# A change to a kernel

A Trainium2 kernel in raw Bass. Each change is traced through the code before it is run; then its result is given, and at the end why.

## The inputs

From the reference program:

~~~python
kernel_name = 'mk_prb_d2_jaxref_r8_2366e5'
~~~

The reference program's inputs, by name, type and shape:

~~~text
L0_attn_x: float32 [2, 1024, 128]
L0_attn_in_proj_w: float32 [512, 128]
L0_attn_A_log: float32 [256, 16]
L0_attn_B_mat: float32 [256, 16]
L0_attn_C_mat: float32 [256, 16]
L0_attn_out_proj_w: float32 [128, 256]
L0_attn_ln_w: float32 [128]
L0_attn_ln_b: float32 [128]
L0_ffn_gate_w: float32 [128, 8]
L0_ffn_sh_gate: float32 [128, 256]
L0_ffn_sh_up: float32 [128, 256]
L0_ffn_sh_down: float32 [256, 128]
L0_ffn_rt_gate: float32 [8, 128, 256]
L0_ffn_rt_up: float32 [8, 128, 256]
L0_ffn_rt_down: float32 [8, 256, 128]
L1_attn_Wq: float32 [128, 128]
L1_attn_bq: float32 [128]
L1_attn_Wk: float32 [128, 128]
L1_attn_bk: float32 [128]
L1_attn_Wv: float32 [128, 128]
L1_attn_bv: float32 [128]
L1_attn_Wp: float32 [128, 128]
L1_attn_bp: float32 [128]
L1_attn_bias_table: float32 [249, 16]
L1_attn_temperature: float32 [1]
L1_ffn_gate_w: float32 [64, 128]
L1_ffn_gate_bias: float32 [64]
L1_ffn_Wg: float32 [64, 88, 128]
L1_ffn_Wu: float32 [64, 88, 128]
L1_ffn_Wd: float32 [64, 128, 88]
L1_ffn_Sg: float32 [176, 128]
L1_ffn_Su: float32 [176, 128]
L1_ffn_Sd: float32 [128, 176]
~~~

## The kernel

This version passes the check below. Parts that the changes do not touch are left out, as marked.

~~~python
import concourse.bass as bass
from concourse import mybir
from contextlib import ExitStack
import numpy as np
F32 = mybir.dt.float32
BF16 = mybir.dt.bfloat16
F16 = mybir.dt.float16
U32 = mybir.dt.uint32
ALU = mybir.AluOpType
ACT = mybir.ActivationFunctionType
X = mybir.AxisListType.X
P = 128
BATCH, LEN, DIM = 2, 1024, 128
TOK = BATCH * LEN
TILES = TOK // P
EPS = 1e-5
HALVES, STATES = 2, 16
SEG = 128
SEGS = TOK // SEG
WARM = 24
WIN = 8
WINDOWS = (SEG + WARM) // WIN
WARM_WINDOWS = WARM // WIN
CH = HALVES * STATES
COL = CH * SEGS
PADSEG = SEG + 2 * WARM
H_MAX = 10.0
E0, I0 = 8, 256
CHUNK = 512
CHUNKS = TOK // CHUNK
CT = CHUNK // P
HEADS, HD = 16, 8
QT = LEN // P
UNITS = HEADS * BATCH
PARTS_Q = (0, 0, 1, 1, 0, 2)
PARTS_K = (0, 1, 0, 1, 2, 0)
KROWS = 65
MAXROW = 8 * len(PARTS_Q)
BIASED = 248
CORNER = 3 * P
STRIPS = ((0, 2 * P), (2 * P, P))
P_SCALE = 8 * float(np.log(2.0))
E1, I1, TOPK, GROUPS, TOPG = 64, 88, 8, 8, 4
MT = TOK * TOPK // P + E1
TURNS = HEADS // 2
FREE_TURNS = 3
TURN = 8
assert MT == 2 * TURN * (2 * TURNS - FREE_TURNS - 1)
SLOTS = MT + 8
KEY = 32768.0
def build(nc, A):
    ctx = ExitStack()
    with ctx:
        def sb(name, shape, dt=F32):
            return ctx.enter_context(nc.sbuf_tensor(name, shape, dt))
        def sem(name):
            return ctx.enter_context(nc.semaphore(name))
# ... lines 58 to 66 left out
        def carve(n):
            cursor[0] += n
            assert cursor[0] <= 34304
            return arena[:, cursor[0] - n:cursor[0]]
# ... lines 71 to 85 left out
        ABC = sb("ABC", [P, 3, CH])
# ... lines 87 to 108 left out
        TE = TILES * E1
        def table():
            return carve(TE).rearrange("p (t e) -> p t e", t=TILES)
# ... lines 112 to 122 left out
        att = xnT[:, :].rearrange("p (t d) -> p t d", t=TILES)
# ... lines 124 to 137 left out
        V = sb("V", [P, TILES, HEADS, HD + 1])
# ... lines 139 to 141 left out
        rec = sb("rec", [P, QT, 4])
# ... lines 143 to 145 left out
        Pt = [silu_g, up]
        PW = 2 * P
# ... lines 148 to 151 left out
        m_th = zeros[:, :].rearrange("p (b n) -> p b n", b=2)
# ... lines 153 to 158 left out
        OT = xsT[:, 0:LEN]
        VW = 3 * (HD + 1)
        Vh = [xsT[:, LEN + 216 * k:LEN + 216 * (k + 1)].bitcast(BF16).rearrange("p (t d) -> p t d", t=TILES) for k in range(2)]
        v_rest = nm[:, :, :].rearrange("p u q -> p (u q)")[:, 0:TILES * (HD + 1)].rearrange("p (t d) -> p t d", t=TILES)
        v_sum = [sb(f"v_sum{k}", [P, 4, 4, HD + 1]) for k in range(2)]
        p_hi_a = sb("p_hi_a", [P, 512])
        p_hi = [a.bitcast(F16).rearrange("p (a n) -> p a n", a=2) for a in (p_hi_a[:, :], xsT[:, LEN + 512:2 * LEN])]
        p_lo = [tail[:, 512 * k:512 * (k + 1)].bitcast(F16).rearrange("p (a n) -> p a n", a=2) for k in range(2)]
        d_parts = nc.dram_tensor("d_parts", (6, P, TOK), BF16).ap()
        d_nm = nc.dram_tensor("d_nm", (3, 2, P, P), BF16).ap()
        d_xs = nc.dram_tensor("d_xs", (SLOTS * P, DIM), F32).ap()
        d_ys = nc.dram_tensor("d_ys", (MT * P, DIM), F32).ap()
        psum = ctx.enter_context(nc.psum_tensor("psum", [P, 8 * 512], F32))
        bank = [psum[:, i * 512:(i + 1) * 512] for i in range(8)]
# ... lines 173 to 208 left out
        lo0_ready = sem("lo0_ready"); lo1_ready = sem("lo1_ready"); v_step = sem("v_step"); OT_read = sem("OT_read"); pair_free = sem("pair_free"); att_ready = sem("att_ready")
        acc_free = sem("acc_free"); OT_psum = sem("OT_psum")
        rec_ready = sem("rec_ready")
        mx_in, mgu_in, mdn_in = ([sem(f"{n}_in{k}") for k in range(2)] for n in ("mx", "mgu", "mdn")); mxT_psum = sem("mxT_psum"); mxT_ready = sem("mxT_ready"); mgu_psum = sem("mgu_psum"); mth_ready = sem("mth_ready")
# ... lines 213 to 217 left out
        U = STATES * 2
        TB = 4
# ... lines 220 to 264 left out
            def load_corner(n):
                sp.dma_start(corner_f[:, :], A["corners"][bass.ds(n, 1)].rearrange("a p n -> p (a n)")).then_inc(corner_in, 16)
            def next_corner(n):
                sp.wait_ge(corner_step, 6 * (n + 2))
                load_corner(n + 2)
# ... lines 270 to 275 left out
            def expert(j):
                return bass.ds(sp.value_load(etab[0:1, bass.ds(j, 1)], min_val=0, max_val=E1 - 1), 1)
            def load_x(j, buf):
                sp.dma_start(m_x[:, buf, :, :], d_xs[bass.ds(j * PW, PW)].rearrange("(a p) d -> p a d", a=2)).then_inc(mx_in[buf], 16)
            def load_gu(experts, buf):
                for a in range(2):
                    sp.dma_start(m_gu[:, buf, a, :], A["w_gu1"][experts[a]].rearrange("a p n -> p (a n)")).then_inc(mgu_in[buf], 16)
            def load_dn(experts, buf):
                for a in range(2):
                    sp.dma_start(m_dn[0:I1, buf, a, :], A["w_dn1"][experts[a]].rearrange("a p n -> p (a n)")).then_inc(mdn_in[buf], 16)
            def experts(j):
                return [expert(2 * j + a) for a in range(2)]
            def pair_loads(it, i):
                j = TURN * it + i
                e_gu, e_dn = experts(j + 3), experts(j + 2)
                sp.wait_ge(mxT_psum, j + 3)
                load_x(j + 4, i % 2)
                sp.wait_ge(mgu_psum, j + 2)
                load_gu(e_gu, (i + 1) % 2)
                sp.wait_ge(my_psum, j + 1)
                load_dn(e_dn, i % 2)
                sp.wait_ge(my_ready, j + 2)
                sp.dma_start(d_ys[bass.ds(j * PW, PW)].rearrange("(a p) d -> p a d", a=2), m_y[:, i % 2, :, :]).then_inc(my_out[i % 2], 16)
# ... lines 299 to 338 left out
        def _(pool):
# ... lines 340 to 353 left out
            def window_inputs(w, buf, h):
                base = SEG + 2 * WARM - WIN - WIN * w
                for m in range(WIN):
                    x_in = xssm[:, h, :, bass.ds(base + m, 1)].rearrange("p s a -> p a s").broadcast_to([P, STATES, SEGS])
                    b_in = ABC[:, 1, h * STATES:(h + 1) * STATES].unsqueeze(2).broadcast_to([P, STATES, SEGS])
                    out = buf[:, m, h * STATES * SEGS:(h + 1) * STATES * SEGS].rearrange("p (d s) -> p d s", d=STATES)
                    last = pool.tensor_tensor(out, x_in, b_in, ALU.mult)
                last.then_inc(ub_ready, 1)
            def gate_mul(n):
                pool.wait_ge(gu_evac, n + 1)
                pool.tensor_tensor(act[:, :, :], silu_g[:, :, :], up[:, :, :], ALU.mult).then_inc(act_ready, 1)
# ... lines 365 to 393 left out
            def rest(n, out, whole, part):
                pool.wait_ge(part_ready, n)
                pool.tensor_tensor(out, whole, part, ALU.subtract).then_inc(rest_step, 1)
# ... lines 397 to 405 left out
            def split_step(n, buf, step):
                f, p = corner_f[:, 0:CORNER], corner_p[:, buf]
                def wide(a):
                    return a.broadcast_to([P, CORNER])
                if step == 0:
                    pool.wait_ge(corner_in, 16 * (n + 1))
                else:
                    pool.wait_ge(corner_step, 6 * n + step)
                out, a, b, op = [(f, f, wide(corner_f[:, CORNER:]), ALU.subtract),
                                 (f, f, wide(inv), ALU.mult),
                                 (p[:, 0, :], f, wide(zero), ALU.add),
                                 (f, f, p[:, 0, :], ALU.subtract),
                                 (p[:, 1, :], f, wide(zero), ALU.add),
                                 (p[:, 2, :], f, p[:, 1, :], ALU.subtract)][step]
                pool.tensor_tensor(out, a, b, op).then_inc(corner_step, 1)
            def split_corner(n, buf):
                for step in range(6):
                    split_step(n, buf, step)
# ... lines 424 to 427 left out
            def dispatch(count):
                for _ in range(min(count, len(rows))):
                    t, k = rows.pop(0)
                    pool.indirect_dma_start(d_xs, bass.IndirectOffsetOnAxis(ap=slots[:, t, k:k + 1], axis=0),
                                            xn1[:, t, :], None).then_inc(scattered, 16)
# ... lines 433 to 439 left out
            def silu_mul(j, k2):
                pool.wait_ge(mth_ready, j + 1)
                pool.tensor_tensor(m_h[0:I1, k2, :], m_th[0:I1, k2, :], m_u[0:I1, k2, :], ALU.mult).then_inc(ma_ready, 1)
            silu_mul(0, 0)
            with pool.Fori(0, TURNS - FREE_TURNS) as it:
# ... lines 445 to 450 left out
            def head_v(n, buf):
                v_n = V[:, :, bass.ds(n, 1), :].rearrange("p t a d -> p t (a d)")
                parts = [Vh[buf][:, :, k * (HD + 1):(k + 1) * (HD + 1)] for k in range(3)]
                nil = zero.unsqueeze(2).broadcast_to([P, TILES, HD + 1])
                pool.tensor_tensor(parts[0], v_n, nil, ALU.add).then_inc(v_step, 1)
                pool.tensor_tensor(v_rest, v_n, nil, ALU.add).then_inc(v_step, 1)
                pool.wait_ge(v_step, 5 * n + 2)
                pool.tensor_tensor(v_rest, v_rest, parts[0], ALU.subtract).then_inc(v_step, 1)
                pool.wait_ge(v_step, 5 * n + 3)
                pool.tensor_tensor(parts[1], v_rest, nil, ALU.add).then_inc(v_step, 1)
                pool.wait_ge(v_step, 5 * n + 4)
                pool.tensor_tensor(parts[2], v_rest, parts[1], ALU.subtract).then_inc(v_step, 1)
            def low_parts(hp, final):
                for k in range(4):
                    for g in range(8):
                        G = 32 * hp + 8 * k + g
                        if g == 4 and k % 2 == 0:
                            pool.wait_ge(pv_done, G - 2)
                        pool.wait_ge(hi1_ready, G + 1)
                        pool.tensor_tensor(p_lo[g % 2][:, 1, :], Pt[g % 2][:, 1, :], p_hi[g % 2][:, 1, :], ALU.subtract).then_inc(lo1_ready, 1)
                        r = 8 * (k % 2) + g
                        if r % 2 == 1 and r < 12 and not (final and k >= 2):
                            split_step(HEADS + 2 * hp + 1 + k // 2, 1 - k // 2, r // 2)
                        if final and (k > 0 or g % 2 == 0):
                            gather()
                        if r == 4 and k == 0:
                            head_v(2 * hp + 1, 1)
                        if r == 4 and k == 2 and not final:
                            head_v(2 * hp + 2, 0)
            pool.wait_ge(nmT_psum, 1)
            head_v(0, 0)
            with pool.Fori(0, TURNS - 1) as hp:
                low_parts(hp, False)
            for b in range(2):
                pool.wait_ge(my_out[b], 16 * (MT // 4 + 1))
                pool.wait_ge(mx_in[b], 16 * (MT // 4 + 2))
                pool.wait_ge(mgu_in[b], 32 * (MT // 4 + 2 - b))
                pool.wait_ge(mdn_in[b], 32 * (MT // 4 + 1))
            returns = [(t, k) for t in range(TILES) for k in range(TOPK)]
            def gather():
                t, k = returns.pop(0)
                if t >= 2 and k == 0:
                    pool.wait_ge(y_used, t - 1)
                pool.indirect_dma_start(ybuf[t % 2][k], None, d_ys, bass.IndirectOffsetOnAxis(ap=slots[:, t, k:k + 1], axis=0)).then_inc(y_in[t % 2], 16)
            low_parts(TURNS - 1, True)
            while returns:
                gather()
        @block.scalar
        def _(sc):
# ... lines 500 to 508 left out
            for g in range(TILES // TB):
                sc.wait_ge(xaT_psum, g + 1)
                sc.activation(xaT[:, g * 512:(g + 1) * 512], bank[2 + g % 2][:, :], ACT.Identity,
                              scale=lnwb[:, 0:1], bias=lnwb[:, 1:2]).then_inc(xaT_ready, 1)
            sc.wait_ge(pads, 1)
            for k in range(HALVES * CHUNKS):
# ... lines 515 to 530 left out
            def window_inputs(w, buf, h):
                for ch in range(h * STATES, (h + 1) * STATES):
                    x_in = xssm[:, h, :, bass.ds(WIN * w, WIN)].rearrange("p s m -> p m s")
                    last = sc.activation(buf[:, :, ch * SEGS:(ch + 1) * SEGS], x_in, ACT.Copy, scale=ABC[:, 1, ch:ch + 1])
                last.then_inc(uf_ready, 1)
            def evac_gu(n):
                for m in range(2):
                    sc.wait_ge(gu_psum, 2 * n + m + 1)
                    sc.activation(silu_g[:, m, :], bank[m][:, :], ACT.Silu)
                    last = sc.activation(up[:, m, :], bank[2 + m][:, :], ACT.Copy)
                last.then_inc(gu_evac, 1)
# ... lines 542 to 566 left out
            for k in range(2 * CHUNKS):
# ... lines 568 to 570 left out
                if k < CHUNKS:
                    sc.activation(out, bank[2 + k % 2], ACT.Identity, scale=inv, bias=bqi).then_inc(qk_ready, 1)
                else:
                    sc.activation(out, bank[2 + k % 2], ACT.Identity, bias=bk).then_inc(qk_ready, 1)
# ... lines 575 to 592 left out
            def x_copy(j, k2):
                sc.wait_ge(mxT_psum, j + 1)
                sc.activation(m_xT[k2], bank[7][:, 0:PW], ACT.Copy).then_inc(mxT_ready, 1)
            def silu_up(j, k2):
                sc.wait_ge(mgu_psum, j + 1)
                sc.activation(m_th[0:I1, k2, :], bank[6][0:I1, 0:PW], ACT.Silu)
                sc.activation(m_u[0:I1, k2, :], bank[6][0:I1, PW:2 * PW], ACT.Copy, scale=2.0).then_inc(mth_ready, 1)
            sc.wait_ge(stacked, 16 * 16)
            x_copy(0, 0)
            x_copy(1, 1)
            silu_up(0, 0)
            with sc.Fori(0, TURNS - FREE_TURNS) as it:
                for i in range(TURN):
# ... lines 606 to 608 left out
                    sc.wait_ge(my_psum, j + 1)
                    sc.wait_ge(my_out[i % 2], 16 * (TURN // 2 * it + i // 2 + 1))
                    sc.activation(m_y[:, i % 2, :, :].rearrange("p a d -> p (a d)"), bank[7][:, PW:2 * PW], ACT.Copy).then_inc(my_ready, 1)
            sc.activation(stat[:, 0, :], stat[:, 1, :], ACT.Copy).then_inc(pv_done, 2)
            def exponentials(hp, experts_too):
                for k in range(4):
                    for g in range(8):
                        G = 32 * hp + 8 * k + g
                        sc.wait_ge(st_psum, G + 1)
                        sc.wait_ge(lo0_ready, G + 1)
                        sc.wait_ge(lo1_ready, G + 1)
                        sc.activation(Pt[g % 2][:, :, :], psum[:, 1024 * (g % 2):1024 * (g % 2) + 1024].rearrange("p (a n) -> p a n", a=2),
                                      ACT.Exp).then_inc(p_ready, 1)
                        if experts_too and g % 4 == 3:
                            i = 2 * k + g // 4
                            sc.wait_ge(mgu_psum, TURN * (hp + TURNS - FREE_TURNS) + i + 2)
                            sc.activation(m_th[0:I1, (i + 1) % 2, :], bank[6][0:I1, 0:PW], ACT.Tanh, scale=0.5).then_inc(mth_ready, 1)
                        sc.wait_ge(p_ready, G + 1)
                        sc.wait_ge(pv_done, G + 1)
                        sc.activation(p_hi[g % 2][:, 0, :], Pt[g % 2][:, 0, :], ACT.Copy).then_inc(hi0_ready, 1)
            with sc.Fori(0, TURNS - 1) as hp:
                exponentials(hp, True)
            exponentials(TURNS - 1, False)
            for g in range(TILES // TB):
                sc.wait_ge(attT_psum, g + 1)
                sc.activation(attT[:, g * 512:(g + 1) * 512], bank[g % 2], ACT.Copy).then_inc(attT_ready, 1)
        @block.tensor
        def _(pe):
# ... lines 637 to 656 left out
            for k in range(2 * HALVES * CHUNKS):
# ... lines 658 to 669 left out
                pe.matmul(bank[4 + k % 2][:, :], w_in[:, m * P:(m + 1) * P], xaT[:, c * CHUNK:(c + 1) * CHUNK],
                          start=True, stop=True).then_inc(proj_psum, 1)
            def gate_up(src, c, n):
                pe.wait_ge(gu_evac, n) if not (isinstance(n, int) and n == 0) else None
                for m in range(2):
                    pe.matmul(bank[m][:, :], w_gu[:, m * P:(m + 1) * P], src[:, c * CHUNK:(c + 1) * CHUNK], start=True, stop=True)
                    pe.matmul(bank[2 + m][:, :], w_gu[:, I0 + m * P:I0 + (m + 1) * P], src[:, c * CHUNK:(c + 1) * CHUNK],
                              start=True, stop=True).then_inc(gu_psum, 1)
            def down(n):
                pe.wait_ge(act_ready, n + 1)
                if not (isinstance(n, int) and n == 0):
                    pe.wait_ge(dn_added, n)
                for q in range(CT):
                    for m in range(2):
                        last = pe.matmul(bank[4][:, q * P:(q + 1) * P], act[:, m, q * P:(q + 1) * P], w_dn[:, m, :],
                                         start=(m == 0), stop=(m == 1))
                last.then_inc(dn_psum, 1)
            def contract(w, i, d):
                step, scan = (f_step, scan_f) if d == 0 else (b_step, scan_b)
                pe.wait_ge(step, 2 * WIN * (w + 1))
                for h in range(HALVES):
                    for s in range(STATES):
                        ch = h * STATES + s
                        last = pe.matmul(bank[5 + i][:, (2 * d + h) * P:(2 * d + h + 1) * P], diagC[:, ch, :],
                                         scan[(3 + i) % 2][:, :, ch * SEGS:(ch + 1) * SEGS],
                                         start=(s == 0), stop=(s == STATES - 1))
                return last
# ... lines 697 to 725 left out
            def transposes(src, dst, done, free):
                for g in range(TILES // TB):
                    if g >= 2:
                        pe.wait_ge(free, g - 1)
                    for i in range(TB):
                        last = pe.transpose(bank[g % 2][:, i * P:(i + 1) * P], src[:, g * TB + i, :], ident[:, :])
                    last.then_inc(done, 1)
# ... lines 733 to 784 left out
            def x_transpose(buf, loads):
                pe.wait_ge(mx_in[buf], 16 * loads)
                for a in range(2):
                    last = pe.transpose(bank[7][:, a * P:(a + 1) * P], m_x[:, buf, a, :], ident[:, :])
                last.then_inc(mxT_psum, 1)
            def pair_gate_up(buf, loads):
                pe.wait_ge(mgu_in[buf], 32 * loads)
                for m in range(2):
                    for a in range(2):
                        last = pe.matmul(bank[6][0:I1, m * PW + a * P:m * PW + (a + 1) * P], m_gu[:, buf, a, m * I1:(m + 1) * I1],
                                         m_xT[buf][:, a * P:(a + 1) * P], start=True, stop=True)
                last.then_inc(mgu_psum, 1)
            def pair_x(it, i):
                pe.wait_ge(my_ready, TURN * it + i + 1)
                x_transpose(i % 2, TURN // 2 * it + (i + 2) // 2 + 1)
            def pair_gu(it, i):
                pe.wait_ge(mxT_ready, TURN * it + i + 2)
                pe.wait_ge(ma_ready, TURN * it + i + 1)
                pair_gate_up((i + 1) % 2, TURN // 2 * it + (i + 1) // 2 + 1)
            def pair_down(it, i):
                pe.wait_ge(mdn_in[i % 2], 32 * (TURN // 2 * it + i // 2 + 1))
                pe.wait_ge(mxT_ready, TURN * it + i + 3)
                for a in range(2):
                    last = pe.matmul(bank[7][:, PW + a * P:PW + (a + 1) * P], m_h[0:I1, i % 2, a * P:(a + 1) * P], m_dn[0:I1, i % 2, a, :],
                                     start=True, stop=True)
                last.then_inc(my_psum, 1)
            def largest(hp, it):
                for k in range(4):
                    u = 4 * hp + k
                    for q in range(QT):
# ... lines 815 to 817 left out
                        for a in range(2):
                            biased = a == 1 and q < 2
                            last = pe.matmul(pair[a], queries, Ks[0:KROWS, bass.ds(u * LEN + a * 512, 512)], start=True, stop=not biased)
                            if biased:
                                if k % 2 == 0 and q == 0:
                                    pe.wait_ge(corner_step, 6 * (2 * hp + k // 2 + 1))
                                off, w = STRIPS[q]
                                for p in range(3):
# ... lines 826 to 842 left out
            last.then_inc(nmT_psum, 1)
            def keys_scores(u, k, g):
                qh, kp = g // 4, g % 4
                for a in range(2):
                    kt = 2 * kp + a
                    out = bank[2 * (g % 2) + a]
                    biased = g == 3
                    last = pe.matmul(out, Ks[0:KROWS, bass.ds(u * LEN + kt * P, P)], Qs[0:KROWS, bass.ds(u * LEN + qh * 512, 512)],
                                     start=True, stop=not biased)
                    if biased:
                        off, w = STRIPS[1 - a]
                        for p in range(3):
                            last = pe.matmul(out[:, 0:w], identb[:, :], corner_p[:, k // 2, p, off:off + w],
                                             start=False, stop=(p == 2))
                last.then_inc(st_psum, 1)
            def with_v(hp, k, g):
                G = 32 * hp + 8 * k + g
                for a in range(2):
                    kt = 2 * (g % 4) + a
                    pe.wait_ge((lo0_ready, lo1_ready)[a], G + 3)
                    for half in (p_hi, p_lo):
                        last = pe.matmul(bank[4 + g // 4][0:VW, :], Vh[k // 2][:, (k % 2) * QT + kt, :], half[g % 2][:, a, :],
                                         start=(kt == 0 and half is p_hi), stop=(kt == QT - 1 and half is p_lo))
                last.then_inc(pv_done, 1)
            def products_back(out, qh):
                for q in range(4):
                    last = pe.transpose(out[:, q * P:(q + 1) * P], OT[:, (4 * qh + q) * P:(4 * qh + q + 1) * P], ident[:, :])
                last.then_inc(OT_psum, 1)
            def attend(hp, it):
                for k in range(4):
                    u = 4 * hp + k
                    for g in range(8):
                        G = 32 * hp + 8 * k + g
                        pe.wait_ge(p_ready, G + 1)
                        if g == 1 and k % 2 == 0:
                            pe.wait_ge(corner_step, 6 * (HEADS + 2 * hp + k // 2 + 1))
                        if it is not None or k < 3 or g < 6:
                            keys_scores(u if g < 6 else u + 1, k, (g + 2) % 8)
                        if g == 1 and k == 0:
                            pe.wait_ge(OT_read, 2 * hp + 1)
                        if it is not None and g % 4 == 1:
                            pair_x(it, 2 * k + g // 4)
                        if it is not None and g % 4 == 2:
                            pair_gu(it, 2 * k + g // 4)
                            pair_down(it, 2 * k + g // 4)
                        if g == 1 and k % 2 == 0:
                            pe.wait_ge(v_step, 5 * (2 * hp + k // 2 + 1))
                        if g == 1 or g == 5:
                            pe.wait_ge(acc_free, 2 * u + g // 4 + 1)
                        if g > 0:
                            with_v(hp, k, g - 1)
                        elif k > 0:
                            with_v(hp, k - 1, 7)
                if it is not None:
                    pe.wait_ge(my_ready, TURN * it + TURN + 1)
                    pe.wait_ge(ma_ready, TURN * it + TURN + 1)
                pe.wait_ge(acc_free, 8 * hp + 9)
                products_back(bank[7], 0)
                with_v(hp, 3, 7)
                pe.wait_ge(acc_free, 8 * hp + 10)
                products_back(bank[6], 1)
            pe.wait_ge(nm_in, 16)
            pe.wait_ge(nmT_ready, 3)
            keys_scores(0, 0, 0)
            keys_scores(0, 0, 1)
            with pe.Fori(0, TURNS - 1) as hp:
                attend(hp, hp + TURNS - FREE_TURNS)
            attend(TURNS - 1, None)
            pe.wait_ge(att_ready, 4 * TURNS + 1)
            transposes(att, attT, attT_psum, attT_ready)
            for g in range(TILES // TB):
# ... lines 914 to 919 left out
        def _(dve):
            steps = [0]
            def link(ins):
                steps[0] += 1
                ins.then_inc(ln_step, 1)
                dve.wait_ge(ln_step, steps[0])
            norms = [0]
            sq_of = [sq]
            def bcast(v):
                return v.unsqueeze(2).broadcast_to([P, TILES, DIM])
            def norm(src, dst, done):
                link(dve.tensor_reduce(stat[:, 0, :], src, X, ALU.add))
                link(dve.tensor_scalar(stat[:, 0, :], stat[:, 0, :], 1.0 / DIM, None, ALU.mult))
                link(dve.tensor_tensor(dst, src, bcast(stat[:, 0, :]), ALU.subtract))
                link(dve.tensor_tensor(sq_of[0], dst, dst, ALU.mult))
                link(dve.tensor_reduce(stat[:, 1, :], sq_of[0], X, ALU.add))
                dve.tensor_scalar(stat[:, 1, :], stat[:, 1, :], 1.0 / DIM, EPS, ALU.mult, ALU.add).then_inc(var_ready, 1)
                norms[0] += 1
                dve.wait_ge(std_ready, norms[0])
                link(dve.reciprocal(stat[:, 3, :], stat[:, 2, :]))
                dve.tensor_tensor(dst, dst, bcast(stat[:, 3, :]), ALU.mult).then_inc(done, 1)
# ... lines 941 to 954 left out
            dve.tensor_tensor(onehot[:, :, :], iota8[:, :].unsqueeze(1).broadcast_to([P, TILES, 8]),
                              topf[:, :, :].broadcast_to([P, TILES, 8]), ALU.is_equal).then_inc(onehot_ready, 1)
            dve.wait_ge(score_ready, 1)
            dve.tensor_tensor(xs, xn, bcast(score[:, :]), ALU.mult).then_inc(xs_ready, 1)
# ... lines 959 to 968 left out
            dve.wait_ge(y_added, 1)
            def window(w, p, first=False, extra=()):
                extra = dict(extra)
                dve.wait_ge(uf_ready, 2 * w + 2)
# ... lines 973 to 988 left out
            def add_down(n, c, weight):
                dve.wait_ge(dn_psum, n + 1)
                for q in range(CT):
                    t = c * CT + q
                    out = bank[4][:, q * P:(q + 1) * P]
                    if weight is None:
                        last = dve.tensor_tensor(resid[:, t, :], resid[:, t, :], out, ALU.add)
                    else:
                        last = dve.scalar_tensor_tensor(resid[:, t, :], out, onehot[:, t, weight], resid[:, t, :], ALU.mult, ALU.add)
                last.then_inc(dn_added, 1)
            def add_y(n, i):
                dve.wait_ge(window_read, n + 2)
                lo = WIN * n
                for d, base in ((0, lo), (1, SEG - WIN - lo)):
                    for h in range(HALVES):
                        dst = y[:, h, :].rearrange("p (s t) -> p s t", s=SEGS)[:, :, bass.ds(base, WIN)]
                        src = bank[5 + i][:, (2 * d + h) * P:(2 * d + h + 1) * P].rearrange("p (m s) -> p s m", m=WIN)
                        last = dve.tensor_tensor(dst, dst, src, ALU.add)
                last.then_inc(y_added, 1)
# ... lines 1008 to 1011 left out
                def lag(n):
                    return lambda: add_down(CHUNKS * (e + 1) + n, n, bass.ds(e, 1))
# ... lines 1014 to 1035 left out
            def three(a, n):
                return a[:, 0:G8 * n].rearrange("p (g k) -> p g k", k=n)
# ... lines 1038 to 1121 left out
            dve.tensor_copy(etab[:, :], bank[0][0:1, 0:2 * P]).then_inc(etab_ready, 1)
            dve.memset(rec[:, :, 0:1], 0.0).then_inc(w8_ready, 1)
            dve.memset(rec[:, :, 1:2], 0.0).then_inc(my_ready, 1)
            dve.memset(rec[:, 4:6, 2:3], 0.0).then_inc(OT_read, 1)
            dve.memset(rec[:, 0:2, 2:3], 0.0).then_inc(lo0_ready, 2)
            dve.memset(rec[:, 2:4, 2:3], 0.0).then_inc(lo1_ready, 2)
            dve.memset(rec[:, 6:8, 2:3], 0.0).then_inc(acc_free, 2)
            dve.memset(rec[:, :, 3:4], 0.0).then_inc(att_ready, 1)
            dve.memset(nmr, 0.0).then_inc(pair_free, 2)
            with dve.Fori(0, HEADS // 2) as hp:
                for k in range(4):
                    for q in range(QT):
                        n = 32 * hp + 8 * k + q
                        dve.wait_ge(sq_psum, n + 1)
                        dve.tensor_reduce(nm[:, bass.ds(4 * hp + k, 1), q:q + 1], psum[:, 1024 * (q % 2):1024 * (q % 2) + 1024].rearrange("p (a n) -> p a n", a=1),
                                          X, ALU.max, negate=True).then_inc(pair_free, 1)
            dve.wait_ge(nmT_psum, 1)
            nps = bank[0][:, 0:2 * P].rearrange("p (c n) -> p c n", c=2)
# ... lines 1140 to 1144 left out
            dve.wait_ge(nmT_ready, 2)
            dve.tensor_tensor(nmT[2][:, :, :], nmr, nmT[1][:, :, :], ALU.subtract).then_inc(nmT_ready, 1)
            def pair_x(it, i):
                dve.wait_ge(mxT_psum, TURN * it + i + 3)
                dve.tensor_copy(m_xT[i % 2], bank[7][:, 0:PW]).then_inc(mxT_ready, 1)
            def pair_h(hp, it, i):
                k2 = (i + 1) % 2
                dve.wait_ge(mth_ready, TURN * it + i + 2)
                dve.scalar_tensor_tensor(m_th[0:I1, k2, :], m_th[0:I1, k2, :], 1.0, bank[6][0:I1, 0:PW], ALU.add, ALU.mult).then_inc(ma_step, 1)
                dve.wait_ge(ma_step, TURN * hp + i + 1)
                dve.tensor_tensor(m_h[0:I1, k2, :], m_th[0:I1, k2, :], bank[6][0:I1, PW:2 * PW], ALU.mult).then_inc(ma_ready, 1)
            def pair_y(it, i):
                dve.wait_ge(my_psum, TURN * it + i + 1)
                dve.wait_ge(my_out[i % 2], 16 * (TURN // 2 * it + i // 2 + 1))
                dve.tensor_copy(m_y[:, i % 2, :, :].rearrange("p a d -> p (a d)"), bank[7][:, PW:2 * PW]).then_inc(my_ready, 1)
            def routed(t):
                dve.wait_ge(y_in[t % 2], 16 * TOPK * (t // 2 + 1))
                for k in range(TOPK):
                    last = dve.scalar_tensor_tensor(resid[:, t, :], ybuf[t % 2][k], w8[:, t, k:k + 1], resid[:, t, :], ALU.mult, ALU.add)
                    if k < TOPK - 1:
                        link(last)
                last.then_inc(y_used, 1)
            def out_of_bank(hp, k, qh):
                dve.wait_ge(pv_done, 32 * hp + 8 * k + 4 * qh + 6)
                dve.tensor_copy(OT[32 * k:32 * k + VW, qh * 512:(qh + 1) * 512], bank[4 + qh][0:VW, :]).then_inc(acc_free, 1)
            def units(hp, it):
                for k in range(4):
                    for g in range(8):
                        G = 32 * hp + 8 * k + g
                        i = 2 * k + g // 4
                        dve.wait_ge(p_ready, G + 1)
                        dve.wait_ge(pv_done, G + 1)
                        dve.tensor_copy(p_hi[g % 2][:, 1, :], Pt[g % 2][:, 1, :]).then_inc(hi1_ready, 1)
                        dve.wait_ge(hi0_ready, G + 1)
                        dve.tensor_tensor(p_lo[g % 2][:, 0, :], Pt[g % 2][:, 0, :], p_hi[g % 2][:, 0, :], ALU.subtract).then_inc(lo0_ready, 1)
                        if g == 1 and k > 0:
                            out_of_bank(hp, k - 1, 1)
                        if g == 5:
                            out_of_bank(hp, k, 0)
                        if it is not None:
                            if g % 4 == 1:
                                pair_x(it, i)
                            if g % 4 == 3:
                                pair_y(it, i)
                                pair_h(hp, it, i)
                        elif g == 7 and k > 0:
                            routed(k - 1)
                out_of_bank(hp, 3, 1)
                dve.wait_ge(att_ready, 4 * hp + 1)
                for qh in range(2):
                    dve.wait_ge(OT_psum, 2 * hp + qh + 1)
                    dve.tensor_reduce(v_sum[qh][:, :, :, :], bank[7 - qh].rearrange("p (q k c) -> p q k c", q=4, k=4)[:, :, :, 0:VW]
                                      .rearrange("p q k (s d) -> p q k d s", s=3), X, ALU.add).then_inc(OT_read, 1)
                    dve.wait_ge(OT_read, 2 * hp + qh + 2)
                    dve.reciprocal(rec[:, 4 * qh:4 * qh + 4, :].unsqueeze(3), v_sum[qh][:, :, :, HD:HD + 1]).then_inc(rec_ready, 1)
                    dve.wait_ge(rec_ready, 2 * hp + qh + 1)
                    for n in range(2):
                        out = att[:, n * QT + 4 * qh:n * QT + 4 * qh + 4, bass.ds(2 * hp * HD, 2 * HD)].rearrange("p q (h d) -> p q h d", h=2)
                        dve.tensor_tensor(out, v_sum[qh][:, :, :, 0:HD].rearrange("p q (h n) d -> p q h n d", h=2)[:, :, :, n, :],
                                          rec[:, 4 * qh:4 * qh + 4, :].rearrange("p q (h n) -> p q h n", h=2)[:, :, :, n:n + 1].broadcast_to([P, 4, 2, HD]),
                                          ALU.mult).then_inc(att_ready, 1)
            dve.wait_ge(scattered, 16 * TILES * TOPK)
            dve.wait_ge(ma_ready, TURN * (TURNS - FREE_TURNS) + 1)
            with dve.Fori(0, TURNS - 1) as hp:
                units(hp, hp + TURNS - FREE_TURNS)
            units(TURNS - 1, None)
            for g in range(TILES // TB):
                dve.wait_ge(fin_psum, g + 1)
                dve.tensor_tensor(resid[:, g * TB:(g + 1) * TB, :], resid[:, g * TB:(g + 1) * TB, :], bank[2 + g].rearrange("p (t d) -> p t d", t=TB), ALU.add).then_inc(fin_ready, 1)
# ... lines 1214 to 1216 left out
def kernel(**inputs):
# ... lines 1218 to 1220 left out
    def t(a):
        return np.ascontiguousarray(a)
    i = {k: np.asarray(v) for k, v in inputs.items()}
    def halves(a):
        return a.reshape(HALVES, P, STATES).transpose(1, 0, 2).reshape(P, CH)
# ... lines 1226 to 1228 left out
    arrays = {
        "x": i["L0_attn_x"].reshape(TOK, DIM),
        "ident": np.eye(P, dtype=np.float32),
        "iota8": np.tile(np.arange(8, dtype=np.float32), (P, 1)),
# ... lines 1233 to 1245 left out
    def corners(strips):
        return table.T[:, np.concatenate(strips + [np.full((P, 1), BIASED)], 1)]
    arrays.update({
        "small": np.concatenate([i["L1_attn_bq"][:, None], i["L1_attn_bk"][:, None], np.tile(i["L1_attn_temperature"], (P, 1)),
                                 rows[:, None].astype(np.float32), rows[:, None].astype(np.float32) + P,
                                 np.tile(table[BIASED], (P, 1))], 1),
        "w_q": i["L1_attn_Wq"], "w_k": i["L1_attn_Wk"], "w_v": i["L1_attn_Wv"], "w_p": i["L1_attn_Wp"],
        "bv_t": np.tile(i["L1_attn_bv"], (P, 1)), "bp_t": np.tile(i["L1_attn_bp"], (P, 1)),
        "strict": np.triu(np.ones((P, P), np.float32), 1), "ones": np.ones((P, P), np.float32),
        "w_gate1": i["L1_ffn_gate_w"].T, "gbias": np.tile(i["L1_ffn_gate_bias"], (P, 1)),
# ... lines 1256 to 1265 left out
    A = {k: nc.dram_tensor("in_" + k, v.shape, mybir.dt.from_np(v.dtype), kind="ExternalInput").ap() for k, v in arrays.items()}
    A["out"] = nc.dram_tensor("out", (TOK, DIM), F32, kind="ExternalOutput").ap()
# ... lines 1268 to 1271 left out
~~~

## The check

Each version is built for the chip and then run in the instruction-level simulator with its race detector on. The run must end, and the outputs must be finite and agree with the reference within bounds. A version can fail by a data race, a semaphore race, a deadlock, NaN or inf, wrong values, a read of memory that it has not written, or a refusal by the build. The simulator fills memory that was never written with NaN and refuses most reads of bytes that still belong to an earlier tile.

## Change 1, to the kernel above

~~~diff
--- before.py
+++ after.py
@@ -45,6 +45,7 @@
 TURNS = HEADS // 2
 FREE_TURNS = 3
 TURN = 8
+LATE = 5
 assert MT == 2 * TURN * (2 * TURNS - FREE_TURNS - 1)
 SLOTS = MT + 8
 KEY = 32768.0
@@ -486,6 +487,7 @@
                 pool.wait_ge(mx_in[b], 16 * (MT // 4 + 2))
                 pool.wait_ge(mgu_in[b], 32 * (MT // 4 + 2 - b))
                 pool.wait_ge(mdn_in[b], 32 * (MT // 4 + 1))
+            pool.wait_ge(my_ready, MT // 2 + 2)
             returns = [(t, k) for t in range(TILES) for k in range(TOPK)]
             def gather():
                 t, k = returns.pop(0)
@@ -610,7 +612,7 @@
                     sc.wait_ge(my_out[i % 2], 16 * (TURN // 2 * it + i // 2 + 1))
                     sc.activation(m_y[:, i % 2, :, :].rearrange("p a d -> p (a d)"), bank[7][:, PW:2 * PW], ACT.Copy).then_inc(my_ready, 1)
             sc.activation(stat[:, 0, :], stat[:, 1, :], ACT.Copy).then_inc(pv_done, 2)
-            def exponentials(hp, experts_too):
+            def exponentials(hp, pairs):
                 for k in range(4):
                     for g in range(8):
                         G = 32 * hp + 8 * k + g
@@ -619,16 +621,16 @@
                         sc.wait_ge(lo1_ready, G + 1)
                         sc.activation(Pt[g % 2][:, :, :], psum[:, 1024 * (g % 2):1024 * (g % 2) + 1024].rearrange("p (a n) -> p a n", a=2),
                                       ACT.Exp).then_inc(p_ready, 1)
-                        if experts_too and g % 4 == 3:
-                            i = 2 * k + g // 4
-                            sc.wait_ge(mgu_psum, TURN * (hp + TURNS - FREE_TURNS) + i + 2)
-                            sc.activation(m_th[0:I1, (i + 1) % 2, :], bank[6][0:I1, 0:PW], ACT.Tanh, scale=0.5).then_inc(mth_ready, 1)
                         sc.wait_ge(p_ready, G + 1)
                         sc.wait_ge(pv_done, G + 1)
                         sc.activation(p_hi[g % 2][:, 0, :], Pt[g % 2][:, 0, :], ACT.Copy).then_inc(hi0_ready, 1)
+                        i = 2 * k + g // 4
+                        if g % 4 == 3 and i < pairs:
+                            sc.wait_ge(mgu_psum, TURN * (hp + TURNS - FREE_TURNS) + i + 2)
+                            sc.activation(m_th[0:I1, (i + 1) % 2, :], bank[6][0:I1, 0:PW], ACT.Tanh, scale=0.5).then_inc(mth_ready, 1)
             with sc.Fori(0, TURNS - 1) as hp:
-                exponentials(hp, True)
-            exponentials(TURNS - 1, False)
+                exponentials(hp, TURN)
+            exponentials(TURNS - 1, 1)
             for g in range(TILES // TB):
                 sc.wait_ge(attT_psum, g + 1)
                 sc.activation(attT[:, g * 512:(g + 1) * 512], bank[g % 2], ACT.Copy).then_inc(attT_ready, 1)
@@ -861,53 +863,62 @@
                     kt = 2 * (g % 4) + a
                     pe.wait_ge((lo0_ready, lo1_ready)[a], G + 3)
                     for half in (p_hi, p_lo):
-                        last = pe.matmul(bank[4 + g // 4][0:VW, :], Vh[k // 2][:, (k % 2) * QT + kt, :], half[g % 2][:, a, :],
+                        last = pe.matmul(bank[4 + g // 4][0:VW, :], Vh[k // 2 % 2][:, (k % 2) * QT + kt, :], half[g % 2][:, a, :],
                                          start=(kt == 0 and half is p_hi), stop=(kt == QT - 1 and half is p_lo))
                 last.then_inc(pv_done, 1)
             def products_back(out, qh):
                 for q in range(4):
                     last = pe.transpose(out[:, q * P:(q + 1) * P], OT[:, (4 * qh + q) * P:(4 * qh + q + 1) * P], ident[:, :])
                 last.then_inc(OT_psum, 1)
-            def attend(hp, it):
-                for k in range(4):
-                    u = 4 * hp + k
-                    for g in range(8):
-                        G = 32 * hp + 8 * k + g
-                        pe.wait_ge(p_ready, G + 1)
-                        if g == 1 and k % 2 == 0:
-                            pe.wait_ge(corner_step, 6 * (HEADS + 2 * hp + k // 2 + 1))
-                        if it is not None or k < 3 or g < 6:
-                            keys_scores(u if g < 6 else u + 1, k, (g + 2) % 8)
-                        if g == 1 and k == 0:
-                            pe.wait_ge(OT_read, 2 * hp + 1)
-                        if it is not None and g % 4 == 1:
-                            pair_x(it, 2 * k + g // 4)
-                        if it is not None and g % 4 == 2:
-                            pair_gu(it, 2 * k + g // 4)
-                            pair_down(it, 2 * k + g // 4)
-                        if g == 1 and k % 2 == 0:
-                            pe.wait_ge(v_step, 5 * (2 * hp + k // 2 + 1))
-                        if g == 1 or g == 5:
-                            pe.wait_ge(acc_free, 2 * u + g // 4 + 1)
-                        if g > 0:
-                            with_v(hp, k, g - 1)
-                        elif k > 0:
-                            with_v(hp, k - 1, 7)
-                if it is not None:
-                    pe.wait_ge(my_ready, TURN * it + TURN + 1)
+            def step(hp, it, s, final=False):
+                G = 32 * hp + s
+                k, g = s // 8, s % 8
+                u, i = 4 * hp + k, s // 4
+                pe.wait_ge(p_ready, G + 1)
+                if s == 36:
+                    pe.wait_ge(my_ready, TURN * it + TURN + 2)
+                    pe.wait_ge(acc_free, 8 * hp + 10)
+                    products_back(bank[7], 1)
+                if g == 1 and k % 2 == 0:
+                    pe.wait_ge(corner_step, 6 * (HEADS + 2 * hp + k // 2 + 1))
+                if not (final and s >= 30):
+                    keys_scores(u if g < 6 else u + 1, k % 4, (g + 2) % 8)
+                if s == 32:
                     pe.wait_ge(ma_ready, TURN * it + TURN + 1)
-                pe.wait_ge(acc_free, 8 * hp + 9)
-                products_back(bank[7], 0)
-                with_v(hp, 3, 7)
-                pe.wait_ge(acc_free, 8 * hp + 10)
-                products_back(bank[6], 1)
+                    pe.wait_ge(acc_free, 8 * hp + 9)
+                    products_back(bank[6], 0)
+                if s == LATE:
+                    pe.wait_ge(OT_read, 2 * hp + 1)
+                if s == 34:
+                    pe.wait_ge(OT_read, 2 * hp + 2)
+                if not final and g % 4 == 1:
+                    pair_x(it, i)
+                if not final and g % 4 == 2:
+                    pair_gu(it, i)
+                    pair_down(it, i)
+                if g == 1 and k % 2 == 0:
+                    pe.wait_ge(v_step, 5 * (2 * hp + k // 2 + 1))
+                if g == 1 or g == 5:
+                    pe.wait_ge(acc_free, 2 * u + g // 4 + 1)
+                if s > 0:
+                    with_v(hp, (s - 1) // 8, (s - 1) % 8)
             pe.wait_ge(nm_in, 16)
             pe.wait_ge(nmT_ready, 3)
             keys_scores(0, 0, 0)
             keys_scores(0, 0, 1)
+            for s in range(LATE):
+                step(0, TURNS - FREE_TURNS, s)
             with pe.Fori(0, TURNS - 1) as hp:
-                attend(hp, hp + TURNS - FREE_TURNS)
-            attend(TURNS - 1, None)
+                for s in range(LATE, 32 + LATE):
+                    step(hp, hp + TURNS - FREE_TURNS, s)
+            for s in range(LATE, 32):
+                step(TURNS - 1, None, s, final=True)
+            with_v(TURNS - 1, 3, 7)
+            pe.wait_ge(OT_read, 2 * TURNS - 1)
+            pe.wait_ge(acc_free, 8 * TURNS + 1)
+            products_back(bank[6], 0)
+            pe.wait_ge(acc_free, 8 * TURNS + 2)
+            products_back(bank[7], 1)
             pe.wait_ge(att_ready, 4 * TURNS + 1)
             transposes(att, attT, attT_psum, attT_ready)
             for g in range(TILES // TB):
@@ -1167,47 +1178,52 @@
             def out_of_bank(hp, k, qh):
                 dve.wait_ge(pv_done, 32 * hp + 8 * k + 4 * qh + 6)
                 dve.tensor_copy(OT[32 * k:32 * k + VW, qh * 512:(qh + 1) * 512], bank[4 + qh][0:VW, :]).then_inc(acc_free, 1)
-            def units(hp, it):
-                for k in range(4):
-                    for g in range(8):
-                        G = 32 * hp + 8 * k + g
-                        i = 2 * k + g // 4
-                        dve.wait_ge(p_ready, G + 1)
-                        dve.wait_ge(pv_done, G + 1)
-                        dve.tensor_copy(p_hi[g % 2][:, 1, :], Pt[g % 2][:, 1, :]).then_inc(hi1_ready, 1)
-                        dve.wait_ge(hi0_ready, G + 1)
-                        dve.tensor_tensor(p_lo[g % 2][:, 0, :], Pt[g % 2][:, 0, :], p_hi[g % 2][:, 0, :], ALU.subtract).then_inc(lo0_ready, 1)
-                        if g == 1 and k > 0:
-                            out_of_bank(hp, k - 1, 1)
-                        if g == 5:
-                            out_of_bank(hp, k, 0)
-                        if it is not None:
-                            if g % 4 == 1:
-                                pair_x(it, i)
-                            if g % 4 == 3:
-                                pair_y(it, i)
-                                pair_h(hp, it, i)
-                        elif g == 7 and k > 0:
-                            routed(k - 1)
-                out_of_bank(hp, 3, 1)
-                dve.wait_ge(att_ready, 4 * hp + 1)
-                for qh in range(2):
-                    dve.wait_ge(OT_psum, 2 * hp + qh + 1)
-                    dve.tensor_reduce(v_sum[qh][:, :, :, :], bank[7 - qh].rearrange("p (q k c) -> p q k c", q=4, k=4)[:, :, :, 0:VW]
-                                      .rearrange("p q k (s d) -> p q k d s", s=3), X, ALU.add).then_inc(OT_read, 1)
-                    dve.wait_ge(OT_read, 2 * hp + qh + 2)
-                    dve.reciprocal(rec[:, 4 * qh:4 * qh + 4, :].unsqueeze(3), v_sum[qh][:, :, :, HD:HD + 1]).then_inc(rec_ready, 1)
-                    dve.wait_ge(rec_ready, 2 * hp + qh + 1)
-                    for n in range(2):
-                        out = att[:, n * QT + 4 * qh:n * QT + 4 * qh + 4, bass.ds(2 * hp * HD, 2 * HD)].rearrange("p q (h d) -> p q h d", h=2)
-                        dve.tensor_tensor(out, v_sum[qh][:, :, :, 0:HD].rearrange("p q (h n) d -> p q h n d", h=2)[:, :, :, n, :],
-                                          rec[:, 4 * qh:4 * qh + 4, :].rearrange("p q (h n) -> p q h n", h=2)[:, :, :, n:n + 1].broadcast_to([P, 4, 2, HD]),
-                                          ALU.mult).then_inc(att_ready, 1)
+            def divide(hp, qh):
+                dve.wait_ge(OT_psum, 2 * hp + qh + 1)
+                dve.wait_ge(att_ready, 4 * hp + 2 * qh + 1)
+                dve.tensor_reduce(v_sum[qh][:, :, :, :], bank[6 + qh].rearrange("p (q k c) -> p q k c", q=4, k=4)[:, :, :, 0:VW]
+                                  .rearrange("p q k (s d) -> p q k d s", s=3), X, ALU.add).then_inc(OT_read, 1)
+                dve.wait_ge(OT_read, 2 * hp + qh + 2)
+                dve.reciprocal(rec[:, 4 * qh:4 * qh + 4, :].unsqueeze(3), v_sum[qh][:, :, :, HD:HD + 1]).then_inc(rec_ready, 1)
+                dve.wait_ge(rec_ready, 2 * hp + qh + 1)
+                for n in range(2):
+                    out = att[:, n * QT + 4 * qh:n * QT + 4 * qh + 4, bass.ds(2 * hp * HD, 2 * HD)].rearrange("p q (h d) -> p q h d", h=2)
+                    dve.tensor_tensor(out, v_sum[qh][:, :, :, 0:HD].rearrange("p q (h n) d -> p q h n d", h=2)[:, :, :, n, :],
+                                      rec[:, 4 * qh:4 * qh + 4, :].rearrange("p q (h n) -> p q h n", h=2)[:, :, :, n:n + 1].broadcast_to([P, 4, 2, HD]),
+                                      ALU.mult).then_inc(att_ready, 1)
+            def step(hp, it, s, final=False):
+                G = 32 * hp + s
+                k, g, i = s // 8, s % 8, s // 4
+                dve.wait_ge(p_ready, G + 1)
+                dve.wait_ge(pv_done, G + 1)
+                dve.tensor_copy(p_hi[g % 2][:, 1, :], Pt[g % 2][:, 1, :]).then_inc(hi1_ready, 1)
+                dve.wait_ge(hi0_ready, G + 1)
+                dve.tensor_tensor(p_lo[g % 2][:, 0, :], Pt[g % 2][:, 0, :], p_hi[g % 2][:, 0, :], ALU.subtract).then_inc(lo0_ready, 1)
+                if g == 1 and k > 0:
+                    out_of_bank(hp, k - 1, 1)
+                if g == 5:
+                    out_of_bank(hp, k, 0)
+                if not final and g % 4 == 1:
+                    pair_x(it, i)
+                if not final and g % 4 == 3:
+                    pair_y(it, i)
+                    pair_h(hp, it, i)
+                if s == 32 or s == 36:
+                    divide(hp, (s - 32) // 4)
+                if final and g == 7 and k > 0:
+                    routed(k - 1)
             dve.wait_ge(scattered, 16 * TILES * TOPK)
             dve.wait_ge(ma_ready, TURN * (TURNS - FREE_TURNS) + 1)
+            for s in range(LATE):
+                step(0, TURNS - FREE_TURNS, s)
             with dve.Fori(0, TURNS - 1) as hp:
-                units(hp, hp + TURNS - FREE_TURNS)
-            units(TURNS - 1, None)
+                for s in range(LATE, 32 + LATE):
+                    step(hp, hp + TURNS - FREE_TURNS, s)
+            for s in range(LATE, 32):
+                step(TURNS - 1, None, s, final=True)
+            out_of_bank(TURNS - 1, 3, 1)
+            divide(TURNS - 1, 0)
+            divide(TURNS - 1, 1)
             for g in range(TILES // TB):
                 dve.wait_ge(fin_psum, g + 1)
                 dve.tensor_tensor(resid[:, g * TB:(g + 1) * TB, :], resid[:, g * TB:(g + 1) * TB, :], bank[2 + g].rearrange("p (t d) -> p t d", t=TB), ALU.add).then_inc(fin_ready, 1)
~~~

### Trace

1. Hunks in order.
 - Constants: `LATE = 5`.
 - Pool: `pool.wait_ge(my_ready, MT // 2 + 2)` before `low_parts(TURNS - 1, True)`.
 - Scalar: `exponentials(hp, pairs)`. The Tanh moves behind the `p_hi` copy, and the final call does one Tanh (`m_th`, bank 6, `mth_ready`).
 - Tensor: `attend` becomes `step`, with steps 0..4 peeled off, the loop on 5..36, and the tail on 5..31. `products_back` goes to bank 6 at s=32 and bank 7 at s=36. It touches `OT_read`, `acc_free`, `my_ready`, `ma_ready`, `Vh[k // 2 % 2]`.
 - Vector: `units` becomes `step` plus `divide` at s=32 and 36, reading bank 6+qh, with `att_ready` waited per half.

2. Pair indices past the turn. At s=33, `i = 8` and the pair is 8·it+8, which is pair 0 of the next turn. The next loop trip starts at s=5, so pair 1 comes next and nothing is doubled. The prologue with hp=0, it=5 covers pair 40 (i=0). The last trip has hp=6, it=11 and does pair 96, one more than the old last pair 95. Are its loads present? `x_transpose(0, 44+5+1)` needs `mx_in[0]` at 16·50, and the pool already waits for 16·(48+2). `pair_gate_up(1, 49)` matches 32·(48+2-1), and `mdn_in[0]` needs 32·49, which is 32·(48+1). All are loaded.

3. Counters of pair 96. `mxT_ready` is two copies, then one per pair: 2+88+9 = 99, and `pair_down` asks 88+8+3 = 99. The Tanh asks `mgu_psum` 8·12+0+2 = 98, and PE gives 1+97 = 98. `pair_y(11, 8)` waits `my_out[0]` at 16·49, the same count the pool awaits. Its increment brings `my_ready` to 1 (the memset) + 97 = 98.

4. Bank 6 at s=32. Is anything still reading pair 7's gate values? PE waits `ma_ready, TURN * it + 9`, which is `pair_h(it, 7)` at DVE s=31, ordered after the Tanh through `mth_ready`. Bank 6 is next written by `pair_gu` at s=34, behind `OT_read, 2 * hp + 2`, the reduce of `divide(hp, 0)` (1+2hp+1). This closes.

5. Bank 7 at s=36. PE waits `my_ready` 8·it+10, `pair_y(it, 8)` at DVE s=35, and `acc_free` 8hp+10, `out_of_bank(hp, 3, 1)` at s=33. That copy needs `pv_done` 32hp+34, given by `with_v` of G=31 on PE step 32. The following write is `pair_x` at s=5 of the next trip, behind `OT_read, 2 * hp + 1`, which for hp+1 is 2hp+3, the reduce of `divide(hp, 1)`. Ordered.

6. `OT` reuse. The next turn's `out_of_bank(hp+1, 0, 0)` runs at DVE s=5, after `divide(hp, 1)` waited for `OT_psum` 2hp+2. Both transposes have finished reading. `v_sum` and `rec` are guarded by `att_ready, 4 * hp + 2 * qh + 1` (initial 1, two per half). `k % 4` keeps the corner index at 0 for k=4, and `Vh[k // 2 % 2]` gives buffer 0 there.

7. Scalar order. For s=31 the `p_hi` copy waits `pv_done` G+1, met by `with_v(29)` at PE step 30. The Tanh follows and releases `pair_h`, on which PE step 32 waits. No cycle inside an ordinary turn.

8. The new pool wait. Which instruction supplies 98? Per step 3, only `pair_y(11, 8)`, in DVE `step(6, 11, 35)`. The other printed supplies are the memset and the five scalar turns (41 together), then DVE pairs 40..95 up to 97. The SP's `wait_ge(my_ready, j + 2)` confirms that pair j yields j+2, so 98 is pair 96.

9. What does DVE step 35 need? G = 32·6+35 = 227, and it begins with `dve.wait_ge(p_ready, G + 1)`, so 228. `p_ready` rises once per Exp, so Exp 227 must have run, and before it Exp 226. Each Exp waits `sc.wait_ge(lo1_ready, G + 1)`: 227 for G=226, 228 for G=227.

10. Who raises `lo1_ready`? The memset gives 2, then pool's `low_parts` gives one per G. The pool's `Fori(0, TURNS - 1)` covers hp 0..6, G 0..223, so the count is 226. PE's wait `G + 3` for its own G agrees with that start value. The next increment, for G=224, lies in `low_parts(TURNS - 1, True)`, which stands after the new wait.

11. Can the count be met another way? Exp 224 needs 225 and Exp 225 needs 226, so both run. Exp 226 needs 227 and stops. PE step 224 (s=32) issues `with_v` for G=223. Its step 225 would issue `with_v` for G=224, which needs `lo1_ready` 227 for a=1, and it stops there after the a=0 matmuls. DVE step 34 waits `p_ready` 227 and stops, so step 35 and `pair_y(11, 8)` are never reached. `my_ready` stays at 97.

12. Is the pool wait possibly overtaken by its later subtract? The pool's stream is executed in program order with the wait in front. The Trainium skill's page on the big picture says each engine has its own instruction stream and synchronises only through semaphores, so nothing else can release it. The older waits in the same place were satisfiable: `my_out[b]` at 16·49 needs only pair 95, whose `pair_y` sits at DVE s=31 (G=223), with `lo1_ready` needed up to 224.

13. Tail. `OT_read, 2 * TURNS - 1` = 15 is 1 + 14 from seven turns, and `acc_free` 65 and 66 match 2+63 and 2+64. These are correct but never reached.

14. Weighing. Bank and buffer reuse across the shifted loop is ordered in the printed lines. The circle is certain on any schedule: pool waits for `my_ready` 98; that waits for DVE step G=227; that waits for Exp 226 and 227; those wait for `lo1_ready` from the pool's last `low_parts`. The left-out lines touch neither the supply of `lo1_ready` nor that of `my_ready`, by the count checks in steps 8 and 10. The forecast is a deadlock near the end of the attention loop.

Verdict before the run: it deadlocks (chance of passing: 3 in 100).

### Result

The version deadlocked.

~~~text
DeadlockException: Deadlock detected!
simulate(): machine quiescent with 10 timeline(s) still parked — deadlock:
  Core 0: PL waits for DVE, DVE waits for ACT, ACT waits for PL.
  The program has branches, so an instruction said to be still to come may never run.
  Core 0: PL is stuck at I-3098 (EventSemaphore, just before kernel.py:471): my_ready (Sem212) is 97 and must be >= 98. DVE I-9292 (TensorCopy, kernel.py:1170) adds 1 on each pass of its loop, and DVE is stuck in that loop at I-9626; 7 more instructions would add to it.
  Core 0: DVE is stuck at I-9626 (EventSemaphore, just before kernel.py:1199): p_ready (Sem186) is 226 and must be >= 227. ACT I-4532 (Activation, kernel.py:622) would add 1, but ACT is stuck at it; 29 more instructions would add to it.
  Core 0: ACT is stuck at I-4532 (Activation, kernel.py:622): lo1_ready (Sem191) is 226 and must be >= 227. PL I-3099 (TensorTensor, kernel.py:471) would add 1, but comes 1 instruction after I-3098, where PL is stuck; 31 more instructions would add to it.
  Core 0: SP is stuck at I-1804 (EventSemaphore, just before kernel.py:333): y_used (Sem217) is 0 and must be >= 4. DVE I-9759 (TensorScalarPtr, kernel.py:1174) would add 1, but comes 69 instructions after I-9626, where DVE is stuck; 15 more instructions would add to it.
  Core 0: PE is stuck at I-7356 (Matmu
~~~

## Trying a fix

Steps 8 to 11 found it: PL's `my_ready` 98 needs DVE step 35 of the last trip, DVE is stuck at `p_ready` 227, and ACT needs `lo1_ready` 227 from PL's G=224 subtract. The wait belongs before the first `gather()`, behind the subtracts for G=224 and G=225.

~~~diff
--- before.py
+++ after.py
@@ -473,5 +473,7 @@
                         if r % 2 == 1 and r < 12 and not (final and k >= 2):
                             split_step(HEADS + 2 * hp + 1 + k // 2, 1 - k // 2, r // 2)
-                        if final and (k > 0 or g % 2 == 0):
+                        if final and k == 0 and g == 4:
+                            pool.wait_ge(my_ready, MT // 2 + 2)
+                        if final and (k > 0 or g >= 4):
                             gather()
                         if r == 4 and k == 0:
@@ -488,5 +490,4 @@
                 pool.wait_ge(mgu_in[b], 32 * (MT // 4 + 2 - b))
                 pool.wait_ge(mdn_in[b], 32 * (MT // 4 + 1))
-            pool.wait_ge(my_ready, MT // 2 + 2)
             returns = [(t, k) for t in range(TILES) for k in range(TOPK)]
             def gather():
~~~

Exp 227 needs `lo1_ready` 228, given by the G=225 subtract, so pair 96 can finish before the new wait after G=228. Every gather still follows `my_ready` 98. The first row still has four gathers, now at g 4 to 7, so `routed` and `y_used` meet the same totals. The risk is a fault in the shifted tail that the deadlock hid; the printed counts close, which makes a pass likely. Chance of passing: 87 in 100.

The patched version passed the check.

The pass confirms that the wait can be met before the first `gather()` and that the shifted tail ends with right values; the patched version was not run on a chip. The patch cures the ring and keeps the skew. It gives up the overlap of the two gathers at g 0 and 2. No run tested the moved wait and the new gather condition apart. The wait on `hi1_ready` for G=228 already implies `pair_y(11, 8)`, so the moved wait is a spare guard.

## Why change 1 failed

The rule comes from the code and the message: a wait may not precede, on its own engine, an increment that its supplier needs. Before the change the last pair was 95, finished within the subtracts of the pool's loop, so waits placed ahead of `low_parts(TURNS - 1, True)` could be met. A chip would hang too; the Trainium skill's page on debugging hangs lists unsatisfiable waits as a cause.

The trace in hindsight. The forecast of the trace was right. Steps 8 to 11 decided it, and the counts they derived are those of the message. Recounting the pair loads (50, 49, 49), `mxT_ready` 99, `pv_done` 34 past 32·hp and `acc_free` 65 and 66 gives the same values.

Step 14 excluded the left-out lines by the count checks; the message settles that for `my_ready` and `lo1_ready`. Step 3's initial `mgu_psum` and `my_out` increments also rest on left-out lines. The closures of steps 4 to 6 on banks 6 and 7 and `OT` agree with the patched version, which leaves that code alone and passes.

To carry over. When a software-pipelining skew moves work into the next turn, recheck each wait for that work's completion: list what the supplying step still needs, and see whether the waiting engine issues any of it only after the wait.
